# A change to a kernel

A Trainium2 kernel in raw Bass. Each change is traced through the code before it is run; then its result is given, and at the end why.

## The inputs

From the reference program:

~~~python
kernel_name = 'mk_gnn_resnorm_d2_gnn_r32_d7b6f4'
~~~

The reference program's inputs, by name, type and shape:

~~~text
x: float32 [3125, 64]
src: int32 [100000]
dst: int32 [100000]
edge_attr_16: float32 [100000, 16]
L0_gnn_W_att: float32 [64, 16]
L0_gnn_W_i: float32 [64, 64]
L0_gnn_b_i: float32 [64]
L0_gnn_W_j: float32 [64, 64]
L0_gnn_b_j: float32 [64]
L0_gnn_W_v: float32 [64, 64]
L0_gnn_b_v: float32 [64]
L0_gnn_res_dense_W: float32 [3, 64, 64]
L0_gnn_res_dense_b: float32 [3, 64]
L0_gnn_res_res_W: float32 [3, 64, 64]
L0_gnn_res_res_b: float32 [3, 64]
L0_gnn_gate: float32 [64]
L1_gnn_l1_wq: float32 [64, 128]
L1_gnn_l1_bq: float32 [128]
L1_gnn_l1_wk: float32 [64, 128]
L1_gnn_l1_bk: float32 [128]
L1_gnn_l1_wv: float32 [64, 128]
L1_gnn_l1_bv: float32 [128]
L1_gnn_l1_ws: float32 [64, 64]
L1_gnn_l1_bs: float32 [64]
L1_gnn_l2_wq: float32 [64, 128]
L1_gnn_l2_bq: float32 [128]
L1_gnn_l2_wk: float32 [64, 128]
L1_gnn_l2_bk: float32 [128]
L1_gnn_l2_wv: float32 [64, 128]
L1_gnn_l2_bv: float32 [128]
L1_gnn_l2_ws: float32 [64, 64]
L1_gnn_l2_bs: float32 [64]
~~~

## The kernel

This version passes the check below. Parts that the changes do not touch are left out, as marked.

~~~python
from contextlib import ExitStack
import concourse.bass as bass
from concourse import mybir
N = 3125
E = 100000
F = 64
R = 16
P = 125
NT = N // P
G = 8
EP = 128
EJ = -(-E // (EP * 2 * G)) * 2 * G
NG = EJ // G
SHORT = E // EP
LONGS = E - EP * SHORT
TAILG = SHORT // G
assert SHORT + 1 <= EJ and TAILG == NG - 1 and LONGS % 16 == 0
HALF = (NT + 1) // 2
HC = HALF * P
LC = HC // 5
CH = 7
LOADS = 2 * 7 + 2
BLK = 4
MW = 112
D = BLK * MW
ND = CH * D
ON = ND // MW
QN = 5
QUINTS = NT // QN
SLOTS = 28
CBUFS = 3
LEAD = 3
PART = 16
PP = PART + LEAD
INVERT = 11
BANKS = 6
EMPTY = 2.0 ** -60
GAP_SCALE = 4.09
GAP_BIAS = -97.2
assert SLOTS == NT + LEAD
assert ND >= N and D <= 512 and MW <= P
FILLS = 50
EARLY_FILLS = 8
FILL = -(-(N * ND + 2 * EP) // (128 * FILLS))
HI = 5
LO = N // HI
LOW = LO + 7
PIECES = 3
BEHIND = 4
KC = N // 2
KEY0 = KC * (ND + 1)
EARLIER = 4 * EP
SPLIT = P // 16 * 16
BIG = 1e30
FLOOR = -1e20
HEADS = 2
EXP_LN_SET = 6
ATT = CH * NT
def build(nc, x, src, dst, edge_attr, W_att, W_i, b_i, W_j, b_j, W_v, b_v, rd_W, rd_b, rr_W, rr_b, gate,
# ... lines 60 to 64 left out
    ALU = mybir.AluOpType
    ACT = mybir.ActivationFunctionType
    AX = mybir.AxisListType.X
    layers = [(wq1, bq1, wk1, bk1, wv1, bv1, ws1, bs1), (wq2, bq2, wk2, bk2, wv2, bv2, ws2, bs2)]
    xj_dram = nc.dram_tensor("xj_rows", [N, F], f32, kind="Internal").ap()
    cnt_dram = nc.dram_tensor("edge_counts", [128 * FILLS * FILL, 1], f32, kind="Internal").ap()
    cnt_fills = cnt_dram.rearrange("(p a b) o -> p a (b o)", p=128, a=FILLS)
    cnt_rows = cnt_dram[0:N * ND, :].rearrange("(t p d) o -> p t (d o)", p=P, t=NT)
    ctx = ExitStack()
    with ctx:
        ctx.enter_context(nc.allow_non_contiguous_dma(reason="short bias columns"))
        def sb(name, cols, dt=f32):
            return ctx.enter_context(nc.sbuf_tensor(name, [128, cols], dt))
        sems = {}
        def sem(name):
            if name not in sems:
                sems[name] = ctx.enter_context(nc.semaphore(name))
            return sems[name]
        T = sb("scores", SLOTS * HEADS * D)
        XH = sb("nodes_and_gaps", QN * D + ON * F)
# ... lines 85 to 92 left out
        CL = sb("counts_and_logs", CBUFS * QN * D)
        WL = sb("layer_weights", 128 + 128 + 128 + 64)
        BR = sb("bias_rows", 2 * 128 + 64)
        BC = sb("bias_columns", 19)
        ident = sb("identity", 128)
# ... lines 98 to 101 left out
        identk = sb("identity_scaled16", 128, f16)
        PS = ctx.enter_context(nc.psum_tensor("PS", [128, 8, 512], f32))
        def grid(t, a, off=0, b=None, parts=128):
            return t[0:parts, off:off + a * b].rearrange("p (a b) -> p a b", b=b)
        X = CL[0:P, 2000:2000 + (NT + 1) * F].rearrange("p (j h f) -> p j h f", h=2, f=F)
        X1 = X1t[0:P, 0:NT * F].rearrange("p (t f) -> p t f", f=F)
        H = Ht[0:P, 0:NT * F].rearrange("p (t f) -> p t f", f=F)
        BD = grid(SKt, 9, 0, 128)
        BDraw = grid(T, 9, 0, 128)
        xT2 = CL[:, 4600:4600 + HC]
        M = kTt[:, 0:HC]
        Z = qTt[:, 0:HC]
        LG = Vt[:, 0:HC]
        XA = hTt[:, 0:HC]
        XJ = T[:, 1200:1200 + HC]
# ... lines 117 to 119 left out
        def take(n):
            at[0] += n
            return at[0] - n
        def taken(n):
            o = take(n)
            return T[:, o:o + n]
        def taken16(n, dt):
            return taken((n + 1) // 2).bitcast(dt)
# ... lines 128 to 155 left out
        def col(n):
            sc[0] += n
            assert sc[0] <= 192
            return small[:, sc[0] - n:sc[0]]
# ... lines 160 to 168 left out
        sums = [PS[0:P, b, 0:HI * F].rearrange("p (h f) -> p h f", h=HI) for b in range(HI)]
        AGG = X
        Ts = T[0:P, :].rearrange("p (s h d) -> p s h d", s=SLOTS, h=HEADS)
        RM, MB = (t[0:P, :].rearrange("p (h d) -> p h d", h=HEADS) for t in (Rt, MBt))
        RP = PS[0:P, 6:8, 0:D]
        C5 = [CL[0:P, r * QN * D:(r + 1) * QN * D].rearrange("p (t d) -> p t d", t=QN) for r in range(CBUFS)]
        qT, kT = qTt[:, :], kTt[:, :]
        V = Vt[0:P, :].rearrange("p (t h c) -> p t h c", t=NT, h=HEADS)
        mrow = small[0:MW, 192:192 + BLK * HEADS]
        G5 = [XH[0:P, r * QN * D // 2:(r + 1) * QN * D // 2].bitcast(bf16).rearrange("p (t d) -> p t d", t=QN) for r in range(2)]
        DN, AOn = SKt[:, 0:D], SKt[:, D:2 * D]
        minus = identk
        o = 2 * D
        head_of = SKt[:, o:o + 128]
        halves = SKt[:, o + 128:o + 192]
        ones = SKt[0:P, o + 192:o + 224]
        O = Ht[0:MW, :].rearrange("p (t f) -> p t f", t=ON)
        lnsum, lnvar = T[0:P, 9000:9000 + NT], T[0:P, 9100:9100 + NT]
        lnsq = grid(T, NT, 10000, F, P)
        osum, ovar = T[0:MW, 9000:9000 + ON], T[0:MW, 9100:9100 + ON]
        osq = grid(T, ON, 10000, F, MW)
        def rows_of(l):
            return slice(F * l, F * l + F)
        def wq_(l):
            return WL[rows_of(l), 0:128]
        def wk_(l):
            return WL[rows_of(l), 128:256]
        def wv_(l):
            return WL[rows_of(l), 256:384]
        def ws_(l):
            return WL[rows_of(l), 384:448]
        skip_and_ws = WL[:, 384:448]
        def h_(l, a, n):
            return hTt[rows_of(l), a:a + n]
        def by_vector(c, i):
            return c == CH - 1 and i % QN in (1, 3, 4)
# ... lines 205 to 216 left out
        score_slot = [PS[0:P, 2 * r:2 * r + 2, 0:D] for r in range(2)]
        part_bank = 2 * (PP % 2)
        def slot_of(i):
            return (i + (i >= PP)) % 2
        AO, DEN = PS[:, 4, 0:D], PS[:, 5, 0:D]
        lin5 = PS[:, 0:5, 0:LC]
        def qk_bank(n):
            return PS[:, n % BANKS, 0:D]
        def product(stage, a):
            return PS[:, (5 * stage + a) % 8, 0:LC]
        def cols(v, a):
            return v[:, a * LC:(a + 1) * LC]
        def five(v):
            return v.rearrange("p (a b) -> p a b", a=5)
        def edge_parts(a):
            cut = LONGS * (SHORT + 1)
            return [(slice(0, LONGS), SHORT + 1, a[0:cut]), (slice(LONGS, EP), SHORT, a[cut:E])]
        def load_features(eng, g, u):
            for q, width, rows in edge_parts(edge_attr):
                v = rows.rearrange("(p j) r -> p (j r)", p=q.stop - q.start)
                n = G * R
                if isinstance(g, int) and g == TAILG:
                    n = (width - g * G) * R
                eng.dma_start(f8[u][q, 0:n], v[:, bass.ds(g * (G * R), n)]).then_inc(sem(f"f_loaded{u}"), 16)
        def load_weights(eng, h):
            eng.wait_ge(sem("bd_zeroed"), 1)
            q = slice(64 * h, 64 * h + 64)
            for i, w in enumerate((W_i, W_j, W_v)):
                eng.dma_start(BDraw[q, i, q], w).then_inc(sem("weights_loaded"), 16)
            for i, w in ((3, rd_W), (6, rr_W)):
                eng.dma_start(BDraw[q, i:i + 3, q], w.rearrange("k g f -> g k f")).then_inc(sem("weights_loaded"), 16)
            for i, b in enumerate((b_i, b_j, b_v, gate)):
                eng.dma_start(BC[q, i:i + 1], b.rearrange("(f o) -> f o", o=1)).then_inc(sem("weights_loaded"), 16)
            for i, b in ((4, rd_b), (7, rr_b)):
                eng.dma_start(BC[q, i:i + 3], b.rearrange("k f -> f k")).then_inc(sem("weights_loaded"), 16)
        block = ctx.enter_context(nc.Block())
        @block.sync
        def _(sp):
            xv = x.rearrange("(t p) f -> p t f", p=P)
            for q in (slice(0, SPLIT), slice(SPLIT, P)):
                sp.dma_start(X[q, :, 0, :], xv[q, 0:HALF, :]).then_inc(sem("x_loaded"), 16)
                sp.dma_start(X[q, 0:NT - HALF, 1, :], xv[q, HALF:NT, :]).then_inc(sem("x_loaded"), 16)
            load_weights(sp, 0)
            sp.wait_ge(sem("edges_padded"), 2)
            for a, dest in ((src, src_i), (dst, dst_i)):
                for q, width, keys in edge_parts(a):
                    sp.dma_start(dest[q, 0:width], keys.rearrange("(p j) -> p j", p=q.stop - q.start)
                                 ).then_inc(sem("edges_loaded"), 16)
            sp.dma_start(Watt, W_att).then_inc(sem("watt_loaded"), 16)
            for u in range(2):
                load_features(sp, u, u)
            sp.wait_ge(sem("fills_set"), 1)
            for a in range(FILLS):
                if a == EARLY_FILLS:
                    sp.wait_ge(sem("xj_stored"), 32)
                sp.dma_start(cnt_fills[:, a, :], cfill).then_inc(sem("counts_cleared"), 16)
            for l, (wq, bq, wk, bk, wv, bv, ws, bs) in enumerate(layers):
                for w, dest in ((wq, wq_(l)), (wk, wk_(l)), (wv, wv_(l)), (ws, ws_(l))):
                    sp.dma_start(dest, w).then_inc(sem("layer_weights"), 16)
                for b, i in ((bq, 12 + l), (bk, 14 + l)):
                    sp.dma_start(BC[:, i:i + 1], b.rearrange("(f o) -> f o", o=1)).then_inc(sem("layer_weights"), 16)
                sp.dma_start(BR[:, 128 * l:128 * l + 128], bv.rearrange("(o f) -> o f", o=1).to_broadcast([128, 128])).then_inc(sem("layer_weights"), 16)
            sp.dma_start(BC[F:128, 16:17], layers[0][7].rearrange("(f o) -> f o", o=1)).then_inc(sem("layer_weights"), 16)
            sp.dma_start(BR[:, 256:320], layers[1][7].rearrange("(o f) -> o f", o=1).to_broadcast([128, F])).then_inc(sem("layer_weights"), 16)
            sp.wait_ge(sem("count_added"), 16 * EJ)
            def load(k):
                c, g = k // QUINTS % CH, k % QUINTS
                if k == CBUFS - 1:
                    sp.wait_ge(sem("y_ready"), 5)
                if k >= CBUFS:
                    sp.wait_ge(sem("scored"), QN * (k - CBUFS + 1))
                for q in (slice(0, SPLIT), slice(SPLIT, P)):
                    sp.dma_start(C5[k % CBUFS][q], cnt_rows[q, g * QN:(g + 1) * QN, c * D:(c + 1) * D]).then_inc(sem(f"count_loaded{k % CBUFS}"), 16)
            sp.wait_ge(sem("sum_blocks"), 1)
            for k in range(2 * CH * QUINTS):
                load(k)
            sp.wait_ge(sem("result_ready"), 1)
            full = N // MW
            sp.dma_start(out[0:full * MW, :].rearrange("(t p) f -> p t f", p=MW), O[:, 0:full, :]).then_inc(sem("stored"), 16)
            sp.dma_start(out[full * MW:N, :], O[0:N - full * MW, full, :]).then_inc(sem("stored"), 16)
            sp.wait_ge(sem("stored"), 32)
        @block.gpsimd
        def _(pool):
            nc.gpsimd.memset(BDraw, 0.0).then_inc(sem("bd_zeroed"), 1)
            nc.gpsimd.iota(src_i[:, SHORT:EJ], pattern=[[0, EJ - SHORT]], base=N, channel_multiplier=0).then_inc(sem("edges_padded"), 1)
            nc.gpsimd.memset(T[:, dst_o + SHORT:dst_o + EJ], 0.0).then_inc(sem("edges_padded"), 1)
            nc.gpsimd.memset(ident[:, :], 0.0).then_inc(sem("ident_zeroed"), 1)
            pool.wait_ge(sem("ident_zeroed"), 1)
            nc.gpsimd.affine_select(out=ident[:, :], in_=ident[:, :], compare_op=ALU.not_equal, fill=1.0, base=0,
                                    pattern=[[-1, 128]], channel_multiplier=1).then_inc(sem("ident_ready"), 1)
            nc.gpsimd.memset(Wblk, 0.0).then_inc(sem("wblk_zeroed"), 1)
            nc.gpsimd.memset(cfill, EMPTY).then_inc(sem("fills_set"), 1)
            nc.gpsimd.iota(iota_i, pattern=[[1, LOW]], base=0, channel_multiplier=0).then_inc(sem("iota_set"), 1)
            nc.gpsimd.memset(low, float(EARLIER)).then_inc(sem("low_set"), 1)
# ... lines 311 to 314 left out
            def settled():
                pool.sem_inc(sem("pool_waited"), 1)
            def gather(g, u, s):
                pool.indirect_dma_start(gx[u][:, s * F:(s + 1) * F], None, xj_dram,
                                        bass.IndirectOffsetOnAxis(ap=dcur[u][:, s:s + 1], axis=0)
                                        ).then_inc(sem(f"gathered{u}"), 16)
            def scatter(h, s, index, value):
                if s % 2 == 0:
                    pool.wait_ge(sem("count_added"), 16 * G * h + 16 * s)
                    settled()
                pool.indirect_dma_start(cnt_dram, bass.IndirectOffsetOnAxis(ap=index[:, s:s + 1], axis=0),
                                        value[:, s:s + 1], None, compute_op=ALU.add
                                        ).then_inc(sem("count_added"), 16)
            def group(g, u, scatters):
                pool.wait_ge(sem("targets_staged"), g + 1)
                if scatters:
                    pool.wait_ge(sem("counts_staged"), 2 * (g - BEHIND) + 2)
                settled()
                for s in range(0, G, 2):
                    if scatters:
                        for e in range(2):
                            scatter(g - BEHIND, s + e, cidx[u], cnt[u])
                    for e in range(2):
                        gather(g, u, s + e)
# ... lines 339 to 349 left out
            for l in range(2):
                def normalize(c):
                    pool.wait_ge(sem("sums_out"), 2 * (l * CH + c + 1))
                    pool.wait_ge(sem("sums_inverted"), 2 * (l * CH + c + 1))
                    nc.gpsimd.tensor_tensor(AOn, AOn, DN, ALU.mult).then_inc(sem("normalized"), 1)
                for c in range(CH):
                    pool.wait_ge(sem("max_spread"), l * CH + c + 1)
# ... lines 357 to 364 left out
        def _(act):
            ssp_n, lin_n = [0], [0]
            def load_exp_ln():
                act.add_instruction(mybir.InstLoadActFuncSet(name=nc.get_next_instruction_name(), engine=mybir.EngineType.Activation, act_func_set_id=EXP_LN_SET, ins=[], outs=[]))
            load_exp_ln()
            load_weights(act, 1)
            def ssp(z):
                k = ssp_n[0]
                ssp_n[0] += 1
                act.wait_ge(sem("ssp_done"), k)
                nc.scalar.activation(LG, z, ACT.Abs).then_inc(sem("ssp_abs"), 1)
                act.wait_ge(sem("ssp_abs"), k + 1)
                nc.scalar.activation(LG, LG, ACT.Exp, scale=-1.0).then_inc(sem("ssp_exp"), 1)
                act.wait_ge(sem("ssp_exp"), k + 1)
                nc.scalar.activation(LG, LG, ACT.Ln, scale=0.5, bias=halfc[:, :]).then_inc(sem("ssp_ln"), 1)
            def lin_bias(b):
                lin_n[0] += 1
                act.wait_ge(sem("lin_done"), lin_n[0])
                act.wait_ge(sem("ssp_done"), ssp_n[0])
                nc.scalar.activation(five(Z), lin5, ACT.Identity, bias=BC[:, b:b + 1]).then_inc(sem("lin_used"), 1)
                act.wait_ge(sem("lin_used"), lin_n[0])
# ... lines 386 to 413 left out
            def copy_fT(g):
                act.wait_ge(sem("fT_in_psum"), g + 1)
                act.wait_ge(sem("g_in_psum"), g)
                nc.scalar.activation(fT, PS[:, 7, 0:EP], ACT.Copy).then_inc(sem("fT_copied"), 1)
            def edge_group(g, last):
                act.wait_ge(sem("messages"), g + 1)
                nc.scalar.activation(pieces[:, 0, :], msg, ACT.Copy).then_inc(sem("piece1"), 1)
                act.wait_ge(sem("left1"), g + 1)
                nc.scalar.activation(pieces[:, 1, :], left, ACT.Copy).then_inc(sem("piece2"), 1)
                if not last:
                    copy_fT(g + 1)
# ... lines 425 to 437 left out
            for k in range(4):
                for a in range(5):
# ... lines 440 to 446 left out
                    act.wait_ge(sem("block_abs"), n + 1)
                    nc.scalar.activation(cols(LG, a), cols(LG, a), ACT.Exp, scale=-1.0).then_inc(sem("block_exp"), 1)
                    act.wait_ge(sem("block_exp"), n + 1)
                    nc.scalar.activation(cols(LG, a), cols(LG, a), ACT.Ln, scale=0.5, bias=halfc[:, :]).then_inc(sem("block_ln"), 1)
            act.wait_ge(sem("y_in_psum"), 1)
            for h in range(2):
# ... lines 453 to 456 left out
            def ln_act(k, rows, squares, var):
                act.wait_ge(sem("ln_centered"), k + 1)
                nc.scalar.activation(squares, rows, ACT.Square).then_inc(sem("ln_squared"), 1)
                act.wait_ge(sem("ln_var"), k + 1)
                nc.scalar.activation(var, var, ACT.Sqrt).then_inc(sem("ln_std"), 1)
            ln_act(0, H, lnsq, lnvar)
            load_exp_ln()
            for b in range(7):
                n = min(4, NT - 4 * b)
                act.wait_ge(sem("h_block"), b + 1)
                nc.scalar.activation(hTt[0:F, 4 * b * P:(4 * b + n) * P], PS[0:F, b, 0:n * P], ACT.Copy
                                     ).then_inc(sem("hT_copied"), 1)
            def logs(k):
                act.wait_ge(sem(f"count_loaded{k % CBUFS}"), 32 * (k // CBUFS + 1))
                nc.scalar.activation(C5[k % CBUFS], C5[k % CBUFS], ACT.Ln, scale=2.0).then_inc(sem("logged"), 1)
            def gaps(k):
                act.wait_ge(sem("logged"), k + 1)
                if k >= 2:
                    act.wait_ge(sem("scores_in_psum"), QN * (k - 1))
                nc.scalar.activation(G5[k % 2], C5[k % CBUFS], ACT.Exp, scale=-GAP_SCALE, bias=BC[0:P, 17:18]).then_inc(sem("gaps_ready"), 1)
            act.wait_ge(sem("gap_bias_set"), 2)
            for l in range(2):
                act.wait_ge(sem("bias_scaled"), 1)
                for c in range(CH):
                    act.wait_ge(sem("qk_in_psum"), 2 * (CH * l + c) + 2)
                    nc.scalar.activation(qT[:, c * D:(c + 1) * D], qk_bank(2 * c + 1), ACT.Identity, scale=0.125, bias=BC[:, 12 + l:13 + l]
                                         ).then_inc(sem("q_copied"), 1)
                if l == 0:
                    for k in range(2):
                        logs(k)
                        gaps(k)
                def spread(c):
                    act.wait_ge(sem("max_in_psum"), l * CH + c + 1)
                    nc.scalar.activation(MB, PS[0:P, 6:8, 0:D], ACT.Copy).then_inc(sem("max_spread"), 1)
                def exps(c, i):
                    act.wait_ge(sem("shifted_by_vector" if by_vector(c, i) else "shifted"), shifts[l, c, i])
                    t = Ts[:, (l * ATT + c * NT + i) % SLOTS]
                    nc.scalar.activation(t, t, ACT.Exp).then_inc(sem("weighed"), 1)
                def copy_sums(c):
                    act.wait_ge(sem("weighted_sums"), l * ATT + (c + 1) * NT)
                    act.wait_ge(sem("projected"), l * CH + c)
                    nc.scalar.activation(DN, DEN, ACT.Identity, bias=BC[:, 18:19]).then_inc(sem("sums_out"), 1)
                    nc.scalar.activation(AOn, AO, ACT.Copy).then_inc(sem("sums_out"), 1)
                def copy_spread(c):
                    act.wait_ge(sem("sums_spread"), l * CH + c + 1)
                    nc.scalar.activation(DN, DEN, ACT.Copy).then_inc(sem("spread_copied"), 1)
                def next_h(c):
                    act.wait_ge(sem("projected"), l * CH + c + 1)
                    nc.scalar.activation(h_(1, c * D, D), PS[F:128, part_bank, 0:D], ACT.Identity, bias=BC[F:128, 16:17]).then_inc(sem("attended"), 1)
                for c in range(CH + 1):
                    for i in range(NT):
                        if c:
                            exps(c - 1, i)
                        if l == 0 and c >= 2 and i == PART + 2:
                            next_h(c - 2)
                        k = QUINTS * (l * CH + c) + i // QN + 2
                        if c < CH and i % QN == 2 and i < NT - QN and k < 2 * CH * QUINTS:
                            logs(k)
                            gaps(k)
                        k = QUINTS * (l * CH + c) + 1
                        if c and i == 1 and k < 2 * CH * QUINTS:
                            gaps(k)
                    if c:
                        copy_sums(c - 1)
                    if c < CH:
                        spread(c)
                    if c:
                        copy_spread(c - 1)
                    k = QUINTS * (l * CH + c) + QUINTS + 1
                    if c < CH and k < 2 * CH * QUINTS:
                        logs(k)
                if l == 0:
                    next_h(CH - 1)
            ln_act(1, O, osq, ovar)
        @block.vector
        def _(dve):
            ssp_n, lin_n = [0], [0]
            def ssp(z, dest):
                ssp_n[0] += 1
                dve.wait_ge(sem("ssp_ln"), ssp_n[0])
                nc.vector.scalar_tensor_tensor(dest, z, 0.0, LG, ALU.max, ALU.add).then_inc(sem("ssp_done"), 1)
            chain = [0]
            def link(ins):
                chain[0] += 1
                ins.then_inc(sem("vector_chain"), 1)
                dve.wait_ge(sem("vector_chain"), chain[0])
            nc.vector.memset(BC[:, 17:18], GAP_BIAS).then_inc(sem("gap_bias_set"), 1)
            nc.vector.memset(BC[:, 18:19], 0.5e-16).then_inc(sem("gap_bias_set"), 1)
            nc.vector.memset(halfc[:, :], 0.5).then_inc(sem("half_set"), 1)
            nc.vector.memset(X[:, HALF - 1, 1, :], 0.0).then_inc(sem("pad_zeroed"), 1)
            dve.wait_ge(sem("ident_ready"), 1)
            nc.vector.tensor_copy(identh[:, :], ident[:, :]).then_inc(sem("ident16_ready"), 1)
            nc.vector.tensor_scalar(identk[:, :], ident[:, :], float(ND), None, ALU.mult).then_inc(sem("ident16_ready"), 1)
            for k in range(HI):
                nc.vector.memset(hi_k[:, k, :], float(k)).then_inc(sem("hi_numbers"), 1)
            dve.wait_ge(sem("trash_iota"), 1)
            link(nc.vector.tensor_copy(trash, trash_i))
# ... lines 554 to 557 left out
            def prepare_edges():
                dve.wait_ge(sem("edges_loaded"), 64)
                nc.vector.tensor_scalar(srch_all, src_i, float(-KC), None, ALU.add).then_inc(sem("edges_ready"), 1)
                nc.vector.tensor_scalar(dsth_all, dst_i, float(-KC), None, ALU.add).then_inc(sem("edges_ready"), 1)
                nc.vector.tensor_copy(dstf_all, dst_i).then_inc(sem("vector_chain"), 1)
                chain[0] += 1
                link(nc.vector.tensor_copy(srcf_all, src_i))
                nc.vector.scalar_tensor_tensor(key_all, srcf_all, float(ND), dstf_all, ALU.mult, ALU.add).then_inc(sem("vector_chain"), 1)
                chain[0] += 1
                link(nc.vector.tensor_scalar(hi_all, srcf_all, float(LO), None, ALU.is_ge))
                for k in range(2, HI + 1):
                    link(nc.vector.scalar_tensor_tensor(hi_all, srcf_all, float(k * LO), hi_all, ALU.is_ge, ALU.add))
                nc.vector.scalar_tensor_tensor(lo_all, hi_all, float(-LO), srcf_all, ALU.mult, ALU.add).then_inc(sem("edges_ready"), 1)
                for e in range(2):
                    link(nc.vector.tensor_scalar(trash_all[:, e:EJ:2], key_all[:, e:EJ:2], -1.0, trash[:, e:e + 1], ALU.mult, ALU.add))
                nc.vector.tensor_scalar(key_all, key_all, float(-KEY0), None, ALU.add).then_inc(sem("edges_ready"), 1)
                dve.wait_ge(sem("edges_ready"), 4)
            def stage_targets(g, u):
                nc.vector.tensor_copy(dcur[u], dst_i[:, bass.ds(g * G, G)]).then_inc(sem("targets_staged"), 1)
            def stage_counts(h, u, first):
                if not first:
                    dve.wait_ge(sem("count_added"), 16 * G * (h - 1))
                nc.vector.tensor_copy(cidx[u], cidx_all[:, bass.ds(h * G, G)]).then_inc(sem("counts_staged"), 1)
                nc.vector.tensor_copy(cnt[u], cnt_all[:, bass.ds(h * G, G)]).then_inc(sem("counts_staged"), 1)
            def stage_keys(g):
                dve.wait_ge(sem("keys_in_psum"), 2 * g)
                nc.vector.tensor_copy(srch, srch_all[:, bass.ds(g * G, G)]).then_inc(sem("keys_staged"), 1)
                nc.vector.tensor_copy(dsth, dsth_all[:, bass.ds(g * G, G)]).then_inc(sem("keys_staged"), 1)
                nc.vector.tensor_copy(keyc, key_all[:, bass.ds(g * G, G)]).then_inc(sem("key_columns"), 1)
            def dedupe(g):
# ... lines 588 to 597 left out
                nc.vector.tensor_copy(cnt_all[:, sl], weight).then_inc(sem("indexed"), 1)
                nc.vector.scalar_tensor_tensor(moved, weight, float(EARLIER), trash_all[:, sl], ALU.is_ge, ALU.mult).then_inc(sem("moved"), 1)
                dve.wait_ge(sem("moved"), g + 1)
                nc.vector.scalar_tensor_tensor(cidx_all[:, sl], key_all[:, sl], float(KEY0), moved, ALU.add, ALU.add).then_inc(sem("indexed"), 1)
            def match_low(g, s, first):
                if not first:
                    dve.wait_ge(sem("tile_summed"), G * (g - 1) + s + 1)
                nc.vector.tensor_scalar(onehot[:, s, :], iota_h, los[:, s:s + 1], None, ALU.is_equal).then_inc(sem("low_matched"), 1)
            def compute(g, u, k, first, counts, last):
                sl = bass.ds(g * G, G)
# ... lines 608 to 644 left out
            def edge_group(g, u, k, first=False, counts=None, last=False, end=False):
                if not end:
                    stage_keys(g + 1)
                compute(g, u, k, first, counts, last)
                if not end:
                    dedupe(g + 1)
# ... lines 651 to 676 left out
            for k in range(3):
# ... lines 678 to 681 left out
                for a in range(5):
                    dve.wait_ge(sem("block_ln"), 5 * k + a + 1)
                    nc.vector.scalar_tensor_tensor(cols(XA, a), cols(Z, a), 0.0, cols(LG, a), ALU.max, ALU.add).then_inc(sem("block_ssp"), 1)
                for a in range(5):
                    dve.wait_ge(sem("product_done"), 10 * k + 5 + a + 1)
                    nc.vector.scalar_tensor_tensor(cols(M, a), product(2 * k + 1, a), BC[:, 7 + k:8 + k], cols(M, a), ALU.add, ALU.add
                                                   ).then_inc(sem("residual_added"), 1)
            for a in range(5):
                dve.wait_ge(sem("block_ln"), 15 + a + 1)
                nc.vector.scalar_tensor_tensor(cols(XA, a), cols(M, a), 0.0, cols(LG, a), ALU.max, ALU.add).then_inc(sem("block_ssp"), 1)
            for a in range(5):
                dve.wait_ge(sem("product_done"), 30 + a + 1)
# ... lines 694 to 699 left out
            def layernorm(k, rows, total, squares, var, dest):
                over = list(rows.shape)
                link(nc.vector.tensor_reduce(total, rows, AX, ALU.add))
                link(nc.vector.tensor_scalar(total, total, 1.0 / F, None, ALU.mult))
                nc.vector.tensor_tensor(rows, rows, total.unsqueeze(2).to_broadcast(over), ALU.subtract).then_inc(sem("ln_centered"), 1)
                dve.wait_ge(sem("ln_squared"), k + 1)
                link(nc.vector.tensor_reduce(var, squares, AX, ALU.add))
                nc.vector.tensor_scalar(var, var, 1.0 / F, 1e-5, ALU.mult, ALU.add).then_inc(sem("ln_var"), 1)
                dve.wait_ge(sem("ln_std"), k + 1)
                link(nc.vector.reciprocal(var, var))
                return nc.vector.tensor_tensor(dest, rows, var.unsqueeze(2).to_broadcast(over), ALU.mult)
# ... lines 711 to 713 left out
            dve.wait_ge(sem("layer_weights"), 16 * LOADS)
            nc.vector.tensor_scalar(BC[:, 12:14], BC[:, 12:14], 0.125, None, ALU.mult).then_inc(sem("bias_scaled"), 1)
            link(nc.vector.memset(head_of, 0.0))
            for g in range(4):
                nc.vector.memset(head_of[32 * g:32 * g + 1, g % 2 * F:g % 2 * F + F], 1.0).then_inc(sem("patterns_set"), 1)
            for h in range(HEADS):
                q = slice(F * h, F * h + F)
                nc.vector.tensor_scalar(halves[q, :], ident[q, q], 0.5, None, ALU.mult).then_inc(sem("patterns_set"), 1)
            nc.vector.memset(ones, 1.0).then_inc(sem("patterns_set"), 1)
            nc.vector.tensor_scalar(minus[:, :], ident[:, :], -1.0, None, ALU.mult).then_inc(sem("patterns_set"), 1)
            for l in range(2):
                if l:
                    dve.wait_ge(sem("projected"), CH)
                    nc.vector.tensor_copy(WL[0:F, 384:448], ident[0:F, 0:F]).then_inc(sem("skip_set"), 1)
                for c in range(CH):
                    dve.wait_ge(sem("qk_in_psum"), 2 * (CH * l + c) + 1)
                    nc.vector.tensor_scalar(kT[:, c * D:(c + 1) * D], qk_bank(2 * c), BC[:, 14 + l:15 + l], None, ALU.add).then_inc(sem("k_copied"), 1)
                bv = BR[0:P, 128 * l:128 * l + 128]
                for b in range(7):
                    n = min(4, NT - 4 * b)
                    dve.wait_ge(sem("v_in_psum"), 7 * l + b + 1)
                    nc.vector.tensor_tensor(V[:, 4 * b:4 * b + n].rearrange("p t h c -> p t (h c)"),
                                            PS[0:P, 6 + b % 2, 0:n * 128].rearrange("p (t c) -> p t c", t=n),
                                            bv.unsqueeze(1).to_broadcast([P, n, 128]), ALU.add).then_inc(sem("v_copied"), 1)
                def score(c, i):
                    n = l * ATT + c * NT + i
                    k = n // QN
                    dve.wait_ge(sem("logged"), k + 1)
                    if n >= SLOTS:
                        dve.wait_ge(sem("weighted_sums"), n - SLOTS + 1)
                    dve.wait_ge(sem("scores_in_psum"), n + 1)
                    nc.vector.tensor_tensor(Ts[:, n % SLOTS], score_slot[slot_of(i)],
                                            C5[k % CBUFS][:, i % QN].unsqueeze(1).to_broadcast([P, HEADS, D]), ALU.add).then_inc(sem("scored"), 1)
                def running(c, i):
                    n = l * ATT + c * NT + i
                    done = (l * CH + c) * (NT - 1) + i - 1
                    dve.wait_ge(sem("scored"), n + 1)
                    if i > 1:
                        dve.wait_ge(sem("max_run"), done)
                    if i == 1:
                        dve.wait_ge(sem("max_spread"), l * CH + c)
                    nc.vector.tensor_tensor(RM if i == NT - 1 else RP, RP if i > 1 else Ts[:, (n - 1) % SLOTS], Ts[:, n % SLOTS], ALU.max
                                            ).then_inc(sem("max_run"), 1)
                def column_max(c):
                    dve.wait_ge(sem("max_moved"), l * CH + c + 1)
                    nc.vector.tensor_reduce(mrow.rearrange("p (h b) -> p h b", h=HEADS),
                                            PS[0:MW, 6:8, 0:BLK * P].rearrange("p h (b c) -> p h b c", b=BLK), AX, ALU.max
                                            ).then_inc(sem("max_reduced"), 1)
                    dve.wait_ge(sem("max_reduced"), l * CH + c + 1)
                    nc.vector.tensor_scalar(mrow, mrow, FLOOR, None, ALU.max).then_inc(sem("max_ready"), 1)
                def shift(c, i):
                    dve.wait_ge(sem("max_spread"), l * CH + c + 1)
                    t = Ts[:, (l * ATT + c * NT + i) % SLOTS]
                    nc.vector.tensor_tensor(t, t, MB, ALU.subtract).then_inc(sem("shifted_by_vector"), 1)
                def invert(c, part):
                    dve.wait_ge(sem("spread_copied"), l * CH + c + 1)
                    q = DN[:, part * D // 2:(part + 1) * D // 2]
                    nc.vector.reciprocal(q, q).then_inc(sem("sums_inverted"), 1)
                def outputs(c):
                    dve.wait_ge(sem("projected"), l * CH + c + 1)
                    nc.vector.tensor_tensor(O[:, BLK * c:BLK * c + BLK, :], PS[0:MW, part_bank, 0:BLK * F].rearrange("p (t f) -> p t f", t=BLK),
                                            BR[0:MW, 256:320].unsqueeze(1).to_broadcast([MW, BLK, F]), ALU.add).then_inc(sem("attended"), 1)
                for c in range(CH + 1):
                    for i in range(NT):
                        if c >= 2 and i in (INVERT, INVERT + 2):
                            invert(c - 2, (i - INVERT) // 2)
                        if c >= 2 and i == PP and l:
                            outputs(c - 2)
                        if c < CH:
                            score(c, i)
                        if c < CH and i >= 2:
                            running(c, i - 1)
                        if c < CH and i == NT - 1:
                            running(c, i)
# ... lines 788 to 797 left out
        def _(pe):
            lin_n = [0]
            def lin(w, v):
                pe.wait_ge(sem("lin_used"), lin_n[0])
                lin_n[0] += 1
                for a in range(5):
                    ins = nc.tensor.matmul(PS[:, a, 0:LC], BD[:, w, :], v[:, a * LC:(a + 1) * LC], start=True, stop=True)
                ins.then_inc(sem("lin_done"), 1)
            pe.wait_ge(sem("ident_ready"), 1)
            pe.wait_ge(sem("x_loaded"), 64)
            pe.wait_ge(sem("pad_zeroed"), 1)
            def to_features(a, name):
                for j in range(HALF):
                    ins = nc.tensor.transpose(block_at[j], a[:, j, :, :].rearrange("p h f -> p (h f)"), ident[0:P, 0:P])
                ins.then_inc(sem(name), 1)
            def to_nodes(a, name):
                for j in range(HALF):
                    ins = nc.tensor.transpose(node_at[j], a[:, j * P:(j + 1) * P], ident[:, :])
                ins.then_inc(sem(name), 1)
            to_features(X, "x_blocks")
            pe.wait_ge(sem("weights_loaded"), 16 * 22)
            for i in range(9):
                ins = nc.tensor.transpose(PS[:, 4 + i // 4, (i % 4) * 128:(i % 4 + 1) * 128], BDraw[:, i, :], ident[:, :])
            ins.then_inc(sem("bd_in_psum"), 1)
            pe.wait_ge(sem("watt_loaded"), 16)
            nc.tensor.transpose(PS[0:R, 7, 0:F], Watt, ident[0:F, 0:F]).then_inc(sem("watt_in_psum"), 1)
            pe.wait_ge(sem("bd_ready"), 2)
            pe.wait_ge(sem("ssp_done"), 1)
# ... lines 826 to 833 left out
            def match_keys(g, b):
                pe.wait_ge(sem("keys_staged"), 2 * g + 2)
                pe.wait_ge(sem("matched"), G * g + 4 * b)
                for s in range(4 * b, 4 * b + 4):
                    o = (s - 4 * b) * EP
                    nc.tensor.matmul(PS[:, 5, o:o + EP], srch[:, s:s + 1].to_broadcast([EP, EP]), identk[:, :], start=True, stop=False)
                    ins = nc.tensor.matmul(PS[:, 5, o:o + EP], dsth[:, s:s + 1].to_broadcast([EP, EP]), identh[:, :], start=False, stop=True)
                ins.then_inc(sem("keys_in_psum"), 1)
            def turn_features(g, u, k):
                pe.wait_ge(sem(f"f_loaded{u}"), 32 * (k + 1))
                pe.wait_ge(sem("fT_copied"), g)
                nc.tensor.transpose(PS[:, 7, 0:EP], f8[u], ident[:, :]).then_inc(sem("fT_in_psum"), 1)
            def filters(g):
                pe.wait_ge(sem("fT_copied"), g + 1)
                pe.wait_ge(sem("messages"), g)
                nc.tensor.matmul(PS[:, 6, :], fT, Wblk, start=True, stop=True).then_inc(sem("g_in_psum"), 1)
            def sum_tile(g, s, first):
                pe.wait_ge(sem("low_matched"), G * g + s + 1)
                pe.wait_ge(sem("tile_spread"), HI * (G * g + s + 1))
                for b in range(HI):
                    for i in range(PIECES):
                        ins = nc.tensor.matmul(PS[:, b, 0:HI * F], onehot[:, s, b * P:b * P + 128], spread[:, s, i].rearrange("p h f -> p (h f)"),
                                               start=first and s == 0 and i == 0, stop=False, skip_group_check=True)
                ins.then_inc(sem("tile_summed"), 1)
            def edge_group(g, u, k, first, last):
                for s in range(G):
                    sum_tile(g, s, first)
                    if last:
                        continue
                    if s == 2:
                        match_keys(g + 1, 0)
                        turn_features(g + 1, 1 - u, k + u)
                    if s == 5:
                        match_keys(g + 1, 1)
                        filters(g + 1)
# ... lines 869 to 883 left out
            for k in range(3):
                for a in range(5):
                    if k:
                        pe.wait_ge(sem("residual_added"), 5 * (k - 1) + a + 1)
                    nc.tensor.matmul(product(2 * k, a), BD[:, 3 + k, :], cols(M, a), start=True, stop=True).then_inc(sem("product_done"), 1)
                for a in range(5):
                    pe.wait_ge(sem("block_ssp"), 5 * k + a + 1)
                    nc.tensor.matmul(product(2 * k + 1, a), BD[:, 6 + k, :], cols(XA, a), start=True, stop=True).then_inc(sem("product_done"), 1)
            for a in range(5):
                pe.wait_ge(sem("block_ssp"), 15 + a + 1)
                nc.tensor.matmul(product(6, a), BD[:, 2, :], cols(XA, a), start=True, stop=True).then_inc(sem("product_done"), 1)
            pe.wait_ge(sem("y_ready"), 5)
            to_nodes(Z, "y_in_psum")
            pe.wait_ge(sem("layer_weights"), 16 * LOADS)
            pe.wait_ge(sem("h_ready"), 1)
            for b in range(7):
                n = min(4, NT - 4 * b)
                for t in range(n):
                    ins = nc.tensor.transpose(PS[0:F, b, t * P:(t + 1) * P], X1[:, 4 * b + t, :], ident[0:P, 0:P])
                ins.then_inc(sem("h_block"), 1)
            pe.wait_ge(sem("hT_copied"), 7)
            pe.wait_ge(sem("hT_cleared"), 1)
            for l in range(2):
                if l:
                    pe.wait_ge(sem("attended"), CH)
                for c in range(CH):
                    for j, (w, copied) in enumerate(((wk_(l), "k_copied"), (wq_(l), "q_copied"))):
                        if c >= BANKS // 2:
                            pe.wait_ge(sem(copied), CH * l + c - BANKS // 2 + 1)
                        nc.tensor.matmul(qk_bank(2 * c + j), w, h_(l, c * D, D), start=True, stop=True).then_inc(sem("qk_in_psum"), 1)
                for b in range(7):
                    if b >= 2:
                        pe.wait_ge(sem("v_copied"), 7 * l + b - 1)
                    for t in range(4 * b, min(4 * b + 4, NT)):
                        ins = nc.tensor.matmul(PS[0:P, 6 + b % 2, t % 4 * 128:(t % 4 + 1) * 128], h_(l, t * P, P), wv_(l), start=True, stop=True)
                    ins.then_inc(sem("v_in_psum"), 1)
                pe.wait_ge(sem("q_copied"), CH * (l + 1))
                pe.wait_ge(sem("k_copied"), CH * (l + 1))
                pe.wait_ge(sem("v_copied"), 7 * (l + 1))
                pe.wait_ge(sem("patterns_set"), 8)
                def scores(c, i):
                    n = l * ATT + c * NT + i
                    if n >= 2:
                        pe.wait_ge(sem("scored"), n if i == PP else n - 2 if i == PP + 1 else n - 1)
                    if c >= 2 and i == PP + 1:
                        pe.wait_ge(sem("attended"), l * CH + c - 1)
                    if i % QN == 0:
                        pe.wait_ge(sem("gaps_ready"), n // QN + 1)
                    for h in range(HEADS):
                        nc.tensor.matmul(score_slot[slot_of(i)][:, h, :], minus[0:P, 0:P], G5[n // QN % 2][:, i % QN, :], start=True, stop=False)
                    for h in range(HEADS):
                        q = slice(F * h, F * h + F)
                        ins = nc.tensor.matmul(score_slot[slot_of(i)][:, h, :], kT[q, i * P:(i + 1) * P], qT[q, c * D:(c + 1) * D], start=False, stop=True)
                    ins.then_inc(sem("scores_in_psum"), 1)
                def move_max(c):
                    pe.wait_ge(sem("max_run"), (l * CH + c + 1) * (NT - 1))
                    for q in range(BLK * HEADS):
                        ins = nc.tensor.transpose(PS[0:MW, 6 + q // BLK, q % BLK * P:(q % BLK + 1) * P], Rt[0:P, q * MW:(q + 1) * MW], ident[0:P, 0:P])
                    ins.then_inc(sem("max_moved"), 1)
                def spread_max(c):
                    pe.wait_ge(sem("max_ready"), l * CH + c + 1)
                    for q in range(BLK * HEADS):
                        ins = nc.tensor.matmul(PS[0:P, 6 + q // BLK, q % BLK * MW:(q % BLK + 1) * MW], mrow[:, q:q + 1].to_broadcast([MW, P]),
                                               ident[0:MW, 0:MW], start=True, stop=True)
                    ins.then_inc(sem("max_in_psum"), 1)
                def weighted(c, i):
                    n = l * ATT + c * NT + i
# ... lines 951 to 960 left out
                    for e in range(i - i % 2, i + 1):
                        for h in range(HEADS):
                            g = 2 * (e % 2) + h
                            ins = nc.tensor.matmul(DEN[32 * g:32 * g + 32, :], ones, Ts[:, (n - i + e) % SLOTS, h, :],
                                                   start=e < 2, stop=e >= NT - 2, skip_group_check=True)
                    ins.then_inc(sem("weighted_sums"), 1 + i % 2)
                def spread_sums(c):
                    pe.wait_ge(sem("sums_out"), 2 * (l * CH + c) + 1)
                    nc.tensor.matmul(DEN, head_of, DN, start=True, stop=True).then_inc(sem("sums_spread"), 1)
                def project(c):
                    pe.wait_ge(sem("normalized"), l * CH + c + 1)
                    pe.wait_ge(sem("scored"), l * ATT + min(ATT, (c + 2) * NT + PP - 1))
                    if l == 1:
                        pe.wait_ge(sem("skip_set"), 1)
                    if l == 0:
                        nc.tensor.matmul(PS[F:128, part_bank, 0:D], halves, AOn, start=True, stop=False)
                        nc.tensor.matmul(PS[F:128, part_bank, 0:D], ws_(0), h_(0, c * D, D), start=False, stop=True).then_inc(sem("projected"), 1)
                        return
                    for q in range(BLK):
                        to, a = PS[0:MW, part_bank, q * F:(q + 1) * F], c * D + q * MW
                        nc.tensor.matmul(to, AOn[:, q * MW:(q + 1) * MW], halves, start=True, stop=False)
                        ins = nc.tensor.matmul(to, hTt[:, a:a + MW], skip_and_ws, start=False, stop=True)
                    ins.then_inc(sem("projected"), 1)
                for c in range(CH + 1):
                    for i in range(LEAD):
# ... lines 986 to 1001 left out
_INS = ['x', 'src', 'dst', 'edge_attr_16', 'L0_gnn_W_att', 'L0_gnn_W_i', 'L0_gnn_b_i', 'L0_gnn_W_j', 'L0_gnn_b_j', 'L0_gnn_W_v', 'L0_gnn_b_v', 'L0_gnn_res_dense_W', 'L0_gnn_res_dense_b', 'L0_gnn_res_res_W', 'L0_gnn_res_res_b', 'L0_gnn_gate', 'L1_gnn_l1_wq', 'L1_gnn_l1_bq', 'L1_gnn_l1_wk', 'L1_gnn_l1_bk', 'L1_gnn_l1_wv', 'L1_gnn_l1_bv', 'L1_gnn_l1_ws', 'L1_gnn_l1_bs', 'L1_gnn_l2_wq', 'L1_gnn_l2_bq', 'L1_gnn_l2_wk', 'L1_gnn_l2_bk', 'L1_gnn_l2_wv', 'L1_gnn_l2_bv', 'L1_gnn_l2_ws', 'L1_gnn_l2_bs']
_OUTS = [((3125, 64), 'float32')]
def kernel(**inputs):
# ... lines 1005 to 1010 left out
    for name in _INS:
        a = _np.ascontiguousarray(inputs[name])
        arrays[f"in_{name}_dram"] = a
        args.append(nc.dram_tensor(f"in_{name}_dram", a.shape, _mybir.dt.from_np(a.dtype), kind="ExternalInput").ap())
    for i, (shape, dtype) in enumerate(_OUTS):
        dt = _mybir.dt.from_np(_np.dtype(dtype))
        args.append(nc.dram_tensor(f"out_{i}_dram", shape, dt, kind="ExternalOutput").ap())
# ... lines 1018 to 1021 left out
~~~

## The check

Each version is built for the chip and then run in the instruction-level simulator with its race detector on. The run must end, and the outputs must be finite and agree with the reference within bounds. A version can fail by a data race, a semaphore race, a deadlock, NaN or inf, wrong values, a read of memory that it has not written, or a refusal by the build. The simulator fills memory that was never written with NaN and refuses most reads of bytes that still belong to an earlier tile.

## Change 1, to the kernel above

~~~diff
--- before.py
+++ after.py
@@ -34,9 +34,7 @@
 PP = PART + LEAD
 INVERT = 11
 BANKS = 6
-EMPTY = 2.0 ** -60
-GAP_SCALE = 4.09
-GAP_BIAS = -97.2
+EMPTY = 0.0
 assert SLOTS == NT + LEAD
 assert ND >= N and D <= 512 and MW <= P
 FILLS = 50
@@ -175,9 +173,7 @@
         qT, kT = qTt[:, :], kTt[:, :]
         V = Vt[0:P, :].rearrange("p (t h c) -> p t h c", t=NT, h=HEADS)
         mrow = small[0:MW, 192:192 + BLK * HEADS]
-        G5 = [XH[0:P, r * QN * D // 2:(r + 1) * QN * D // 2].bitcast(bf16).rearrange("p (t d) -> p t d", t=QN) for r in range(2)]
         DN, AOn = SKt[:, 0:D], SKt[:, D:2 * D]
-        minus = identk
         o = 2 * D
         head_of = SKt[:, o:o + 128]
         halves = SKt[:, o + 128:o + 192]
@@ -469,12 +465,7 @@
             def logs(k):
                 act.wait_ge(sem(f"count_loaded{k % CBUFS}"), 32 * (k // CBUFS + 1))
                 nc.scalar.activation(C5[k % CBUFS], C5[k % CBUFS], ACT.Ln, scale=2.0).then_inc(sem("logged"), 1)
-            def gaps(k):
-                act.wait_ge(sem("logged"), k + 1)
-                if k >= 2:
-                    act.wait_ge(sem("scores_in_psum"), QN * (k - 1))
-                nc.scalar.activation(G5[k % 2], C5[k % CBUFS], ACT.Exp, scale=-GAP_SCALE, bias=BC[0:P, 17:18]).then_inc(sem("gaps_ready"), 1)
-            act.wait_ge(sem("gap_bias_set"), 2)
+            act.wait_ge(sem("sum_bias_set"), 1)
             for l in range(2):
                 act.wait_ge(sem("bias_scaled"), 1)
                 for c in range(CH):
@@ -484,7 +475,6 @@
                 if l == 0:
                     for k in range(2):
                         logs(k)
-                        gaps(k)
                 def spread(c):
                     act.wait_ge(sem("max_in_psum"), l * CH + c + 1)
                     nc.scalar.activation(MB, PS[0:P, 6:8, 0:D], ACT.Copy).then_inc(sem("max_spread"), 1)
@@ -512,10 +502,6 @@
                         k = QUINTS * (l * CH + c) + i // QN + 2
                         if c < CH and i % QN == 2 and i < NT - QN and k < 2 * CH * QUINTS:
                             logs(k)
-                            gaps(k)
-                        k = QUINTS * (l * CH + c) + 1
-                        if c and i == 1 and k < 2 * CH * QUINTS:
-                            gaps(k)
                     if c:
                         copy_sums(c - 1)
                     if c < CH:
@@ -540,8 +526,7 @@
                 chain[0] += 1
                 ins.then_inc(sem("vector_chain"), 1)
                 dve.wait_ge(sem("vector_chain"), chain[0])
-            nc.vector.memset(BC[:, 17:18], GAP_BIAS).then_inc(sem("gap_bias_set"), 1)
-            nc.vector.memset(BC[:, 18:19], 0.5e-16).then_inc(sem("gap_bias_set"), 1)
+            nc.vector.memset(BC[:, 18:19], 0.5e-16).then_inc(sem("sum_bias_set"), 1)
             nc.vector.memset(halfc[:, :], 0.5).then_inc(sem("half_set"), 1)
             nc.vector.memset(X[:, HALF - 1, 1, :], 0.0).then_inc(sem("pad_zeroed"), 1)
             dve.wait_ge(sem("ident_ready"), 1)
@@ -720,7 +705,6 @@
                 q = slice(F * h, F * h + F)
                 nc.vector.tensor_scalar(halves[q, :], ident[q, q], 0.5, None, ALU.mult).then_inc(sem("patterns_set"), 1)
             nc.vector.memset(ones, 1.0).then_inc(sem("patterns_set"), 1)
-            nc.vector.tensor_scalar(minus[:, :], ident[:, :], -1.0, None, ALU.mult).then_inc(sem("patterns_set"), 1)
             for l in range(2):
                 if l:
                     dve.wait_ge(sem("projected"), CH)
@@ -752,15 +736,15 @@
                         dve.wait_ge(sem("max_run"), done)
                     if i == 1:
                         dve.wait_ge(sem("max_spread"), l * CH + c)
-                    nc.vector.tensor_tensor(RM if i == NT - 1 else RP, RP if i > 1 else Ts[:, (n - 1) % SLOTS], Ts[:, n % SLOTS], ALU.max
-                                            ).then_inc(sem("max_run"), 1)
+                    if i == NT - 1:
+                        nc.vector.scalar_tensor_tensor(RM, RP, FLOOR, Ts[:, n % SLOTS], ALU.max, ALU.max).then_inc(sem("max_run"), 1)
+                        return
+                    nc.vector.tensor_tensor(RP, RP if i > 1 else Ts[:, (n - 1) % SLOTS], Ts[:, n % SLOTS], ALU.max).then_inc(sem("max_run"), 1)
                 def column_max(c):
                     dve.wait_ge(sem("max_moved"), l * CH + c + 1)
                     nc.vector.tensor_reduce(mrow.rearrange("p (h b) -> p h b", h=HEADS),
                                             PS[0:MW, 6:8, 0:BLK * P].rearrange("p h (b c) -> p h b c", b=BLK), AX, ALU.max
-                                            ).then_inc(sem("max_reduced"), 1)
-                    dve.wait_ge(sem("max_reduced"), l * CH + c + 1)
-                    nc.vector.tensor_scalar(mrow, mrow, FLOOR, None, ALU.max).then_inc(sem("max_ready"), 1)
+                                            ).then_inc(sem("max_ready"), 1)
                 def shift(c, i):
                     dve.wait_ge(sem("max_spread"), l * CH + c + 1)
                     t = Ts[:, (l * ATT + c * NT + i) % SLOTS]
@@ -920,20 +904,16 @@
                 pe.wait_ge(sem("q_copied"), CH * (l + 1))
                 pe.wait_ge(sem("k_copied"), CH * (l + 1))
                 pe.wait_ge(sem("v_copied"), 7 * (l + 1))
-                pe.wait_ge(sem("patterns_set"), 8)
+                pe.wait_ge(sem("patterns_set"), 7)
                 def scores(c, i):
                     n = l * ATT + c * NT + i
                     if n >= 2:
                         pe.wait_ge(sem("scored"), n if i == PP else n - 2 if i == PP + 1 else n - 1)
                     if c >= 2 and i == PP + 1:
                         pe.wait_ge(sem("attended"), l * CH + c - 1)
-                    if i % QN == 0:
-                        pe.wait_ge(sem("gaps_ready"), n // QN + 1)
-                    for h in range(HEADS):
-                        nc.tensor.matmul(score_slot[slot_of(i)][:, h, :], minus[0:P, 0:P], G5[n // QN % 2][:, i % QN, :], start=True, stop=False)
                     for h in range(HEADS):
                         q = slice(F * h, F * h + F)
-                        ins = nc.tensor.matmul(score_slot[slot_of(i)][:, h, :], kT[q, i * P:(i + 1) * P], qT[q, c * D:(c + 1) * D], start=False, stop=True)
+                        ins = nc.tensor.matmul(score_slot[slot_of(i)][:, h, :], kT[q, i * P:(i + 1) * P], qT[q, c * D:(c + 1) * D], start=True, stop=True)
                     ins.then_inc(sem("scores_in_psum"), 1)
                 def move_max(c):
                     pe.wait_ge(sem("max_run"), (l * CH + c + 1) * (NT - 1))
~~~

### Trace

1. Hunks in the diff's order.
- `EMPTY` goes from 2^-60 to 0.0; `GAP_SCALE` and `GAP_BIAS` are dropped. `cfill`, and so `cnt_dram`, take the new value.
- `G5` (an alias in `XH`) and `minus` (an alias of `identk`) are dropped.
- `gaps` goes, with its waits on `logged` and `scores_in_psum` and its increments of `gaps_ready`; the Scalar wait becomes `sum_bias_set` >= 1.
- The `gaps` calls go from the layer prologue and from the c, i loops.
- `BC[:, 17:18]` is no longer set; column 18 increments `sum_bias_set`.
- The write of `minus` goes, with one `patterns_set` increment.
- `running` at i == NT-1 becomes a `scalar_tensor_tensor` with `FLOOR`; `column_max` loses its clamp and increments `max_ready` directly.
- `scores` loses the gap matmuls and the `gaps_ready` wait; the key/query matmuls get `start=True`; `patterns_set` is awaited at 7.

2. Semaphore counts. `patterns_set` gets 4 from `head_of` rows, 2 from `halves` and 1 from `ones`, which is 7. The awaited 7 is the full total, so no partial set of increments can meet it. `sum_bias_set` gets exactly 1 and 1 is awaited. `max_ready` gets one increment per c from the reduce, and `spread_max` waits for `l * CH + c + 1`. `max_reduced` has no printed waiter left. `gaps_ready` and `gap_bias_set` have none either. These counts agree.

3. Does dropping `gaps` leave `logs` out of order or starved? In the prologue k = 0, 1. For c = 0, i = 2, 7, 12, 17 give k = 2, 3, 4, 5, and the call after the i loop gives 6. For c = 1, i = 2 gives 5+0+2 = 7. The last trip, l = 1 and c = 6, has base 65: k = 67, 68, 69, then 70 and 71 are refused by `k < 2 * CH * QUINTS` = 70. Every k from 0 to 69 appears once, in order. No group is skipped.

4. Could a load overwrite C5 before a reader finishes? `load(k)` for k >= 3 waits for `scored` >= 5*(k-2); for k = 3 that is 5, the five scores of group 0. `score` waits for `logged` >= k+1 before it reads. The load thus follows both the Ln and the additions. The exponent that also read C5 is gone, so no other Scalar reader remains.

5. Removed PE waits. `gaps_ready` protected `G5`, which nobody reads now. Does it also protect PSUM? At n = 0 `score_slot[0]` is banks 0 and 1, last used by `qk_bank`; `q_copied` >= 7 and `k_copied` >= 7 per layer cover those reads. At n = 2 the wait is `scored` >= 1, which frees slot 0. At i = 19 slot_of gives 0 and the wait is `scored` >= n; at i = 20 it is n-2 as before, with the `attended` wait for the part bank. Slot reuse therefore stays closed by `scored`.

6. Accumulation flags. Each head h has its own bank of the slot, and now one matmul with `start=True, stop=True`. The Trainium skill's PSUM page says that a `first_mm` matmul clears the bits of its bank and quadrants and overwrites. K = 64 rows, 125 output partitions, 448 columns: one bank, whole area read by `score` rewritten each time.

7. New Vector instruction: `scalar_tensor_tensor(RM, RP, FLOOR, Ts[...], ALU.max, ALU.max)`. RP is PSUM, Ts is SBUF, RM is SBUF, all fp32 of shape [125, 2, 448], and FLOOR is an immediate. That is one PSUM tensor input, which the PSUM page allows. Its waits, `scored` >= n+1 and `max_run` >= done, stand above the branch. The `return` skips nothing else. Increments per c remain 24 = NT-1, matching `move_max`. The legality question is answered by the operands themselves.

8. `mrow`. The reduce writes it after `max_moved`, and PE reads after `max_ready`. The write for c+1 is behind `max_run`, whose i = 1 step waits for `max_spread`, which follows the PE read of `mrow`. No race appears.

9. Now the values. `nc.gpsimd.memset(cfill, EMPTY)` fills every count with 0.0. The 100000 edges can touch at most 100000 of 3125*3136, about 9.8 million, cells of `cnt_rows`. So nearly all cells of each `C5` block are exactly 0 after the scatters. `activation(C5, C5, ACT.Ln, scale=2.0)` then evaluates Ln(0). Before, the argument was 2^-59 and the result about -40.9. By the mathematical function the result is -inf; the ScalarE page says ±0 has a per-function special result, without naming Ln's.

10. Does the -inf turn into NaN later? `score`: finite + (-inf) = -inf in `Ts`. `running` for i = 1..23: max keeps -inf in RP where a node has no edge. At i = 24 the max with -1e20 makes RM finite before the transposes. Then `mrow` and `MB` are finite: >= -1e20. `shift`: -inf minus finite is -inf. `exps`: Exp(-inf) = 0, which the ScalarE page gives as the special result of exp. `weighted` reads zeros. Column D positions past N have no edges: all weights 0, denominators 0.5e-16 + 0.5e-16, finite reciprocal. The arithmetic ends finite, and no NaN is produced.

11. Is an infinity on the way harmless, though? The removed code bears on that. With the old values a gap was Exp(-4.09 * -40.9 - 97.2), about exp(70), 2.5e30, subtracted through PE: a large but finite mask, bought with a full Exp pass per block and two more matmuls per score. A real edge gave at most a value near exp(-97.2) times a small factor, negligible. That machinery only kept the mask below the floor without an infinity. After the change infinities are written by Scalar into `C5`, by Vector into `Ts` and into RP, from the first `logs(0)` of layer 0 and in every c. A simulator that demands finite values of what instructions write stops at that first Ln. The printed check names finite outputs explicitly and does not settle intermediates, so this is strong but not certain.

12. The left-out lines of `weighted`, `compute` and `dedupe` hold no printed use of `G5`, `minus` or column 17; they cannot be judged further. Building looks undisturbed, since no dropped name remains in the printed code.

13. Weighing. Synchronization, slots, flags and operands hold, and the clamp moved ahead of the transpose closes the NaN path. The one certain new event is Ln of exact zero at `logs(0)`, putting -inf in `C5` on every schedule. The forecast is a stop on a non-finite value there; the alternative is a pass if only outputs are examined, since Exp turns every infinity into 0.

Verdict before the run: it produces NaN or inf (chance of passing: 36 in 100).

### Result

The version produced NaN or inf.

~~~text
NonfiniteError: dt.float32@counts_and_logs_set:[[6720, 125], [1, 2240]]_acted has 277064 nonfinite elements, 98.95142857142856%
~~~

## Trying a fix

Steps 9 and 13 found it: `logs(0)` takes Ln of exact zeros. 277064 of 125 × 2240 = 280000 results in `counts_and_logs`, 98.95 %, are nonfinite; 6720 is its row, `CBUFS * QN * D`. A repair needs a nonzero `EMPTY` and a finite mask far below `FLOOR`.

~~~diff
--- before.py
+++ after.py
@@ -35,5 +35,5 @@
 INVERT = 11
 BANKS = 6
-EMPTY = 0.0
+EMPTY = 2.0 ** -60
 assert SLOTS == NT + LEAD
 assert ND >= N and D <= 512 and MW <= P
@@ -723,5 +723,8 @@
                     n = l * ATT + c * NT + i
                     k = n // QN
-                    dve.wait_ge(sem("logged"), k + 1)
+                    if i % QN == 0:
+                        dve.wait_ge(sem("logged"), k + 1)
+                        nc.vector.scalar_tensor_tensor(C5[k % CBUFS], C5[k % CBUFS], BIG, C5[k % CBUFS], ALU.mult, ALU.min).then_inc(sem("gaps_widened"), 1)
+                    dve.wait_ge(sem("gaps_widened"), k + 1)
                     if n >= SLOTS:
                         dve.wait_ge(sem("weighted_sums"), n - SLOTS + 1)
~~~

An empty cell gives Ln(2^-59), about -40.9, and the minimum with its product by `BIG` gives about -4.1e31: finite and below `FLOOR`. A real count gives at least 0.69 and stays as it is. Each block is widened once, before its five scores, and `load` still follows `scored`. The risk is the new in-place Vector instruction, or a second fault in the lines that the failing run never reached; both look small. Chance of passing: 85 in 100.

The patched version passed the check.

The run confirms that the nonzero `EMPTY`, which keeps the Ln finite, ends the stop, and that outputs agree with the finite mask; the patched version was not run on a chip. It cures the fault. Given up is the zero fill, and one Vector pass per block before its scores is added; the Exp pass and gap matmuls stay out. "A repair needs a nonzero `EMPTY`" is too strong: a positive Ln bias could serve. "At least 0.69" rests on left-out lines of `dedupe`.

## Why change 1 failed

The result decides the rule: the simulator rejects a nonfinite value that an activation writes, even when it stays inside the kernel. Before the change `EMPTY = 2.0 ** -60` kept the Ln finite, and `gaps` built the steep mask from it.

Whether a chip would be harmed is open: the ScalarE page gives exp of -inf as 0. If Ln(0) is -inf, the moved `FLOOR` clamp and the Exp would, by step 10, carry the arithmetic to finite outputs; this was not run.

The trace in hindsight. Steps 9 and 11 decided it and hold: zero-filled counts reach `ACT.Ln`, and the stop comes at that Ln.

The result settles step 11's open doubt, whether a nonfinite intermediate is rejected although the outputs could be finite. That was a guess, since the check's text demands finite outputs and lists NaN or inf as a failure without saying where. Step 10's claim that the infinities would fade to 0 was not run: the simulator stopped at the Ln, and the patched version carries a finite mask instead. The path through `weighted` lies partly in left-out lines.

The pass of the patched version supports the waits, flags and operands of steps 2 to 8 as far as that version keeps them.

To carry over. When a change replaces a small positive fill with exact zero, follow that zero into each function that reads it and is not finite there, such as Ln. This simulator stops on a nonfinite intermediate, even if a later clamp and Exp would make it finite.
